# A change to a kernel

A Trainium2 kernel in raw Bass. Each change is traced through the code before it is run; then its result is given, and at the end why.

## The inputs

From the reference program:

~~~python
kernel_name = 'mk_decoder_postln_d1_seqx_r4_c6f8db'
~~~

The reference program's inputs, by name, type and shape:

~~~text
x: float32 [1, 2048, 256]
ctx_1024: float32 [1, 1601, 256]
L0_attn_Wq: float32 [256, 1024]
L0_attn_Wkv: float32 [256, 2048]
L0_attn_Wout: float32 [1024, 256]
L0_attn_b_out: float32 [256]
L0_attn_pos_emb: float32 [64, 64]
L0_xattn_Wq: float32 [256, 256]
L0_xattn_bq: float32 [256]
L0_xattn_Wk: float32 [256, 256]
L0_xattn_bk: float32 [256]
L0_xattn_Wv: float32 [256, 256]
L0_xattn_bv: float32 [256]
L0_xattn_Wo: float32 [256, 256]
L0_xattn_bo: float32 [256]
L0_ffn_U1: float32 [256, 64]
L0_ffn_V1: float32 [64, 1024]
L0_ffn_b1: float32 [1024]
L0_ffn_U2: float32 [1024, 64]
L0_ffn_V2: float32 [64, 256]
L0_ffn_b2: float32 [256]
~~~

## The kernel

This version passes the check below. Parts that the changes do not touch are left out, as marked.

~~~python
import concourse.bass as bass
from concourse import mybir
from contextlib import ExitStack
F32 = mybir.dt.float32
F32R = mybir.dt.float32r
I16 = mybir.dt.int16
I32 = mybir.dt.int32
ALU = mybir.AluOpType
ACT = mybir.ActivationFunctionType
AX = mybir.AxisListType
N, D = 2048, 256
H, C, T = 16, 64, 64
P = 128
NT = N // P
DC = D // P
BANK = 512
PAIRS = NT // 2
G = H * PAIRS
STEP = N // PAIRS
W = 176
BITS = 7
VW = C + 1
# ... lines 23 to 29 stand in the diff
LATE_SLOTS = 10
WINDOW0, WINDOW1 = 3, 6
FIRST = 4
LASTP = G - PAIRS
LASTV = G - NT
M = 1601
MT = (M + P - 1) // P
MR = M - (MT - 1) * P
MB = [(b * BANK, min(BANK, M - b * BANK)) for b in range((M + BANK - 1) // BANK)]
EARLY = 5
def wait_apart(eng, sem, value, waited):
    eng.wait_ge(sem, value)
    eng.sem_inc(waited, 1)
def slots_before(g, late):
    if late:
        return SLOTS0 + SLOTS * LASTP + LATE_SLOTS * (g - LASTP)
    return SLOTS0 + SLOTS * g
class Slots:
    def __init__(self, first=False, proj=True):
        self.turn0 = 0
        self.last = [1, 2, 3, 4]
        at = 6 if first else 5
        self.qk, self.values = at, at + 1
        at += 2 if proj else 0
# ... lines 54 to 62 stand in the diff
    def take(c, n):
        at[0] += c * n
        return flat[:, at[0] - c * n:at[0]].rearrange("p (c n) -> p c n", n=n)
# ... lines 66 to 75 left out
def attention(nc, A):
    x, Wq, Wkv, pos = A["x"], A["L0_attn_Wq"], A["L0_attn_Wkv"], A["L0_attn_pos_emb"]
    ident, attn, satmin, started, waited = A["ident"], A["attn"], A["satmin"], A["ident_ready"], A["waited"]
    with ExitStack() as ctx:
        def sb(name, shape, dt=F32):
            return ctx.enter_context(nc.sbuf_tensor(name, shape, dt))
        def pb(name, shape, dt=F32):
            return ctx.enter_context(nc.psum_tensor(name, shape, dt))
        def sem(name):
# ... lines 85 to 102 stand in the diff
        tanh = sb("tanh", [P, 2, W])
        twoP = sb("twoP", [P, 2, W])
        cut = sb("cut", [P, 2, W])
        rnd = sb("rnd", [P, 2, W])
        flo = rnd
        frac = cut
        dist = sb("dist", [P, 2, W], I16)
        mask = sb("mask", [P, BITS, 2, W], I16)
        z = sb("z", [P, 2, 2, W])
        prod = sb("prod", [P, 2, W])
        corr = prod
        ones = sb("ones", [P, W])
        twos = sb("twos", [P, W])
        ramp = sb("ramp", [P, 2, W])
        posx = cut[:, 0, 0:T]
# ... lines 118 to 121 left out
        Sc = pb("Sc", [P, 4 * BANK])
        near = pb("near", [P, BANK])
        ring = [pb(f"ring{i}", [P, BANK]) for i in range(2)]
        out = pb("out", [P, BANK])
        xs = probs[:, :, :].rearrange("p a (t d) -> p (a t) d", d=D)
        near_win = near[:, 0:2 * (W + T)].rearrange("p (i w) -> p i w", w=W + T)[:, :, 0:W]
        near_E = near[:, 0:2 * (W + T)].rearrange("p (i w) -> p i w", w=W + T)[:, :, W:W + T]
        x_in = [sem(f"x_in{j}") for j in range(NT // 4)]
# ... lines 130 to 135 stand in the diff
        dve_consts = sem("dve_consts")
        ramped = sem("ramped")
        tabled = sem("tabled")
        slot_full = sem("slot_full")
        slot_out = sem("slot_out")
        near_full = sem("near_full")
# ... lines 142 to 151 left out
        scanned = sem("scanned")
        shifted = sem("shifted")
        prod_done = sem("prod_done")
# ... lines 155 to 163 stand in the diff
                 + [f"mask {b}" for b in reversed(range(BITS))]
                 + [f"shift {b}" for b in reversed(range(1, BITS))]
                 + ["fractions", "slopes", "last shift"])
        CH = len(CHAIN)
        @block.sync
        def _(sp):
            for j in range(NT // 4):
                sp.dma_start(xs[:, 4 * j:4 * j + 4, :],
                             x[0, 4 * j * P:4 * (j + 1) * P, :].rearrange("(t p) d -> p t d", p=P))\
# ... lines 173 to 189 stand in the diff
                    sp.dma_start(wv[:, :, :],
                                 Wkv[:, bass.ds((h + 1) // 2 * 2 * C + H * C, 2 * C)]
                                 .rearrange("(c p) n -> p c n", p=P)).then_inc(w_in, 16)
            def load_tile(g):
                sp.dma_start(xv[:, :, :], xT[:, :, bass.ds((g % NT) * P, P)]).then_inc(xv_in, 16)
# ... lines 195 to 258 stand in the diff
            pool.wait_ge(consts, 1)
            nc.gpsimd.iota(rampi[:, :, :], [[0, 2], [-2, W]], base=2 * (W - 1),
                           channel_multiplier=0).then_inc(consts, 1)
            for half in range(2):
                pool.wait_ge(consts, 2 + half)
# ... lines 264 to 292 stand in the diff
                nc.scalar.activation(V[:, 0:2, bass.ds(s * 2, 2), 0:C].rearrange("p e t c -> p t e c"),
                                     ring[1][:, 0:4 * C].rearrange("p (t e c) -> p t e c", c=C, e=2),
                                     ACT.Copy).then_inc(slot_out, 1)
            def values(g, base, k):
                act.wait_ge(slot_full, base + k + 1)
                nc.scalar.activation(V[:, bass.ds((g // NT + 1) % 2 * 2, 2), g % NT, 0:C],
                                     ring[k % 2][:, 0:2 * C].rearrange("p (e c) -> p e c", c=C),
                                     ACT.Copy).then_inc(slot_out, 1)
            def near_tanh(c):
                act.wait_ge(near_full, c + 1)
                nc.scalar.activation(tanh[:, :, :],
                                     near_win, ACT.Tanh, scale=0.5).then_inc(near_out, 1)
# ... lines 305 to 311 stand in the diff
                    near_table(0)
                if s == WINDOW1:
                    act.wait_ge(scanned, 2)
                    near_tanh(1)
            def transposed(u, base, slots):
                for s in range(4):
                    k = slots[s]
                    act.wait_ge(slot_full, base + k + 1)
                    nc.scalar.activation(probsT[:, u, 4 * s:4 * s + 4, :],
                                         ring[k % 2][:, :].rearrange("p (t q) -> p t q", q=P),
                                         ACT.Copy).then_inc(slot_out, 1)
            def scale(g, u, base, k):
# ... lines 324 to 326 left out
                nc.scalar.activation(attn[:, t * 2 + u, bass.ds(h * C, C)], ring[k % 2][:, 0:C], ACT.Copy,
                                     scale=rsum[:, u:u + 1]).then_inc(slot_out, 1)
            def empty_halves(g, u):
                act.wait_ge(out_full, g * 2 + u + 1)
                nc.scalar.activation(halves[:, u, :], out[:, 0:P], ACT.Copy).then_inc(halves_out, 1)
            def exps(g, u):
                act.wait_ge(bias_ready, g * 2 + u + 1)
                for half in range(2):
# ... lines 335 to 341 stand in the diff
                    empty_halves(g - 1, 0)
                    scale(g - 1, 0, base, at.turn0)
                    transposed(1, base, at.last)
                if near:
                    act.wait_ge(corr_done, g + 1)
                    near_table(g + 1)
                exps(g, 0)
# ... lines 349 to 355 stand in the diff
                    scale(g - 1, 1, base, at.turn1)
                transposed(0, base, at.now)
                if far:
# ... lines 359 to 377 stand in the diff
            transposed(1, base, at.last)
            empty_halves(G - 1, 1)
            scale(G - 1, 1, base, 5)
        @block.tensor
        def _(pe):
            pe.wait_ge(started, 2)
            for s in range(8):
# ... lines 385 to 387 left out
                for j in range(4):
                    last = nc.tensor.transpose(ring[s % 2][:, j * P:(j + 1) * P],
# ... lines 390 to 402 stand in the diff
            def project_values(s, base, k, ahead=False):
                if not ahead:
                    pe.wait_ge(xv_in, (s - PAIRS) * 16 + 16)
                pe.wait_ge(slot_out, base + k - 1)
                for i in range(2 if ahead else 1):
                    for c in range(DC):
                        tile = xT[:, c, (2 * s + i) * P:(2 * s + i + 1) * P] if ahead else xv[:, c, :]
                        last = nc.tensor.matmul(ring[k % 2][:, i * 2 * C:(i + 1) * 2 * C],
                                                tile, wv[:, c, :],
# ... lines 412 to 440 stand in the diff
                pe.wait_ge(slot_out, base + k - 1)
                for j in range(4):
                    last = nc.tensor.transpose(ring[k % 2][:, j * P:(j + 1) * P],
                                               probs[:, u, (4 * s + j) * P:(4 * s + j + 1) * P], ident[:, :])
                last.then_inc(slot_full, 1)
            def outputs(g, u, base, slots, empty=True, tiles=range(NT)):
# ... lines 447 to 449 left out
                    wait_apart(pe, v_in, g // PAIRS * 16 + 16, waited)
                for t in tiles:
# ... lines 452 to 458 stand in the diff
            def turn(g, u, base, k):
                pe.wait_ge(halves_out, g * 2 + u + 1)
# ... lines 461 to 472 stand in the diff
                if not first:
                    wait_apart(pe, exp_done, g * 4, waited)
                logits(par, 0, 1)
                if not first:
                    turn(g - 1, 0, base, at.turn0)
                    for s in range(4):
# ... lines 479 to 486 stand in the diff
                    outputs(g - 1, 1, base, at.last, tiles=range(FIRST, NT))
                wait_apart(pe, exp_done, g * 4 + 1, waited)
                logits(par, 1, 0)
                wait_apart(pe, exp_done, g * 4 + 2, waited)
                logits(par, 1, 1)
                if not first:
                    turn(g - 1, 1, base, at.turn1)
                for s in range(4):
                    transposes(0, base, at.now, s)
                if far:
                    pe.wait_ge(near_out, g * 2 + 4)
# ... lines 498 to 521 stand in the diff
            for s in range(4):
                transposes(1, base, at.last, s)
            outputs(G - 1, 1, base, at.last)
            turn(G - 1, 1, base, 5)
        @block.vector
        def _(dve):
# ... lines 528 to 531 left out
            dve.wait_ge(pos_in, 32)
            nc.vector.tensor_scalar(table[:, :], posx[:, ::-1], cut[:, 0, T - 1:T], float(C) ** 0.5,
# ... lines 534 to 540 stand in the diff
            nc.vector.memset(satmin[:, :], 1e30).then_inc(ramped, 1)
            def after_scan(c, step):
                wait_apart(dve, scanned, c * SC + (SCANS.index(step) + 1), waited)
            def after(c, step):
                wait_apart(dve, shifted, c * CH + (CHAIN.index(step) + 1), waited)
# ... lines 546 to 550 left out
            def round_positions(c):
                after_scan(c, "scan 1")
                nc.vector.tensor_scalar(rnd[:, :, :], twoP[:, :, :], 2.0 * T - 3.0, RND2,
# ... lines 554 to 556 left out
            def scan_floors(c):
                after_scan(c, "round")
                for i in range(2):
                    nc.vector.tensor_tensor_scan(flo[:, i, ::-1], twos[:, :], rnd[:, i, ::-1], RND2 - 2.0,
                                                 ALU.add, ALU.min).then_inc(shifted, 1)
            def distances(c):
                after(c, "floor 1")
                nc.vector.tensor_tensor(dist[:, :, :], ramp[:, :, :], flo[:, :, :],
                                        ALU.subtract).then_inc(shifted, 1)
            def masks(c):
                after(c, "distances")
                for b in reversed(range(BITS)):
                    nc.vector.tensor_scalar(mask[:, b, :, :], dist[:, :, :], 2 << b, None,
                                            ALU.bitwise_and).then_inc(shifted, 1)
            def shift(c, b):
                top = b == BITS - 1
                after(c, f"mask {b}" if top else f"shift {b + 1}")
                if top:
                    wait_apart(dve, near_out, c * 2 + 2, waited)
                k = W - (1 << b)
                nc.vector.copy_predicated(z[:, 0, :, 0:k], mask[:, b, :, 0:k],
                                          z[:, 0, :, 1 << b:W]).then_inc(shifted, 1)
            def clamp(c):
                nc.vector.tensor_scalar(cut[:, :, :], twoP[:, :, :], 2.0 * T - 3.0, 1.0,
                                        ALU.min, ALU.add).then_inc(shifted, 1)
            def fractions(c):
                nc.vector.scalar_tensor_tensor(frac[:, :, :], flo[:, :, :], RND2, cut[:, :, :],
                                               ALU.subtract, ALU.subtract).then_inc(shifted, 1)
            def slopes(c):
                after(c, "shift 1")
                nc.vector.tensor_tensor(z[:, 1, :, 1:W], z[:, 0, :, 0:W - 1], z[:, 0, :, 1:W],
                                        ALU.subtract).then_inc(shifted, 1)
            def last_shift(c):
                after(c, "slopes")
                for i in range(2):
                    last = nc.vector.copy_predicated(
                        z[:, :, i, 1:W - 1], mask[:, 0, i, 1:W - 1].unsqueeze(1).broadcast_to([P, 2, W - 2]),
                        z[:, :, i, 2:W])
                last.then_inc(shifted, 1)
            def corrections(c):
                dve.wait_ge(prod_done, c + 1)
                nc.vector.scalar_tensor_tensor(corr[:, :, 1:W], prod[:, :, 1:W], -0.5, z[:, 0, :, 1:W],
                                               ALU.mult, ALU.add).then_inc(corr_done, 1)
            def half_max(g, u, half):
                dve.wait_ge(bank_full, g * 4 + (u * 2 + half + 1))
# ... lines 602 to 624 left out
            def body(g, late=False, first=False, chain=True, scan=True):
                c = g + 1
                base = slots_before(g, late)
                half_max(g, 0, 0)
                if not first:
                    corrections(g)
                add_window(g, 0)
                if chain:
                    scan_floors(c)
                window_max(g, 0)
                bias(g, 0)
                if chain:
                    distances(c)
                if not first:
                    add_halves(g - 1, 1)
                if chain:
                    clamp(c)
                if not first:
                    invert(g - 1, 1, base)
                if chain:
                    masks(c)
                    shift(c, 6)
                    shift(c, 5)
                half_max(g, 1, 0)
                if chain:
                    shift(c, 4)
                add_window(g, 1)
                if chain:
                    shift(c, 3)
                window_max(g, 1)
                if chain:
                    shift(c, 2)
                bias(g, 1)
                if chain:
                    shift(c, 1)
                    fractions(c)
                    slopes(c)
                add_halves(g, 0)
                if scan:
                    scan_positions(c + 1)
                invert(g, 0, None if first else base + (Slots().turn0 + 1))
                if scan:
                    round_positions(c + 1)
                if chain:
                    last_shift(c)
# ... lines 670 to 693 left out
def general_attention(nc, A):
    x, Wq, Wkv, pos = A["x"], A["L0_attn_Wq"], A["L0_attn_Wkv"], A["L0_attn_pos_emb"]
    ident, attn, satmin, waited = A["ident"], A["attn"], A["satmin"], A["waited"]
    with ExitStack() as ctx:
        def sb(name, shape, dt=F32):
            return ctx.enter_context(nc.sbuf_tensor("all_" + name, shape, dt))
        def pb(name, shape, dt=F32):
            return ctx.enter_context(nc.psum_tensor("all_" + name, shape, dt))
        def sem(name):
            return ctx.enter_context(nc.semaphore("all_" + name))
# ... lines 704 to 714 left out
        q_now = sb("q_now", [C, P])
        posx = sb("posx", [C, T])
        table = sb("table", [C, T])
# ... lines 718 to 724 left out
        probsT = sb("probsT", [P, NT, P])
        nbias = sb("nbias", [P, 1])
        rsum = sb("rsum", [P, 1])
        Sc = pb("Sc", [P, 4 * BANK])
        tab = pb("tab", [P, BANK])
        ring = [pb(f"ring{i}", [P, BANK]) for i in range(2)]
# ... lines 731 to 737 left out
        w_in = sem("w_in")
        xv_in = sem("xv_in")
        consts = sem("consts")
        slot_full = sem("slot_full")
        slot_out = sem("slot_out")
# ... lines 743 to 759 left out
        block = ctx.enter_context(nc.Block())
# ... lines 761 to 764 left out
        def _(sp):
            with sp.If(needed(sp) > 0):
# ... lines 767 to 774 left out
                with sp.Fori(0, H) as h:
                    wait_apart(sp, slot_full, h * HEAD + X_SLOTS, waited)
                    for dst, src, lo in ((wq, Wq, 0), (wk, Wkv, 0), (wv, Wkv, H * C)):
                        sp.dma_start(dst[:, :, :], src[:, bass.ds(h * C + lo, C)]
                                     .rearrange("(c p) n -> p c n", p=P)).then_inc(w_in, 16)
                    for s in range(PAIRS):
                        wait_apart(sp, slot_full, h * HEAD + (X_SLOTS + 2 * (N // BANK) + s), waited)
                        sp.dma_start(xv[:, :, :], xT[:, :, s * 2 * P:(s + 1) * 2 * P]).then_inc(xv_in, 16)
        @block.scalar
        def _(act):
            with act.If(needed(act) > 0):
                def empty(n, par, dst, src, **kw):
                    act.wait_ge(slot_full, n + 1)
                    nc.scalar.activation(dst, src, ACT.Copy, **kw).then_inc(slot_out, 1)
                act.wait_ge(consts, 2)
                for s in range(X_SLOTS):
                    half, c = s // 4, s % 4 // 2
                    at = half * N // 2 + s % 2 * BANK
                    empty(s, s % 2, xT[:, c, at:at + BANK], ring[s % 2][:, :])
                with act.Fori(0, H) as h:
                    base = h * HEAD + X_SLOTS
                    for b in range(N // BANK):
                        empty(base + b, b % 2, qT[:, b * BANK:(b + 1) * BANK], ring[b % 2][0:C, :],
                              scale=C ** -0.5)
# ... lines 799 to 803 left out
                    with act.Fori(0, NT) as t:
                        u = h * NT + t
                        act.wait_ge(slot_out, h * HEAD + t * 4 + (X_SLOTS + PROJ))
                        nc.scalar.activation(q_now[:, :], qT[:, bass.ds(t * P, P)], ACT.Copy).then_inc(q_ready, 1)
                        act.wait_ge(logits_full, u + 1)
                        nc.scalar.activation(probs[:, :], Sc[:, :], ACT.Tanh, scale=0.5).then_inc(tanh_done, 1)
                        nc.scalar.activation(etab[:, :], tab[:, 0:T], ACT.Copy).then_inc(etab_done, 1)
# ... lines 811 to 817 left out
        def _(pe):
            pe.wait_ge(sat_done, 1)
            nc.tensor.transpose(out[0:1, 0:P], satrow[:, 0:1], ident[:, :]).then_inc(sat_turned, 1)
            with pe.If(needed(pe) > 0):
                for s in range(X_SLOTS):
                    half, c = s // 4, s % 4 // 2
                    pe.wait_ge(x_in, 16 * half + 16)
                    if s >= 2:
                        pe.wait_ge(slot_out, s - 1)
                    for j in range(4):
                        lo = (s % 2 * 4 + j) * D + c * P
# ... lines 829 to 831 left out
                pe.wait_ge(consts, 4)
                with pe.Fori(0, H) as h:
# ... lines 834 to 852 left out
                    with pe.Fori(0, NT) as t:
# ... lines 854 to 861 left out
                        for s in range(4):
                            wait_apart(pe, slot_out, h * HEAD + t * 4 + (X_SLOTS + PROJ + s - 1), waited)
                            for j in range(4):
                                lo = (4 * s + j) * P
# ... lines 866 to 929 left out
def cross_and_ffn(nc, A, out):
    with ExitStack() as ctx:
        def sb(name, shape, dt=F32):
            return ctx.enter_context(nc.sbuf_tensor(name, shape, dt))
        def pb(name, shape, dt=F32):
            return ctx.enter_context(nc.psum_tensor(name, shape, dt))
        def sem(name):
            return ctx.enter_context(nc.semaphore(name))
        ident, attn, started, waited = A["ident"], A["attn"], A["ident_ready"], A["waited"]
# ... lines 939 to 960 left out
        at = sb("at", [P, KI * P])
# ... lines 962 to 986 left out
        half = sb("half", [P, 1])
# ... lines 988 to 990 left out
        Sc = pb("Sc2", [P, 4 * BANK])
        ring = [pb(f"ring2{i}", [P, BANK]) for i in range(2)]
# ... lines 993 to 1001 left out
        slot_out = sem("slot_out2")
# ... lines 1003 to 1043 left out
        block = ctx.enter_context(nc.Block())
# ... lines 1045 to 1102 left out
            def body(t, X=True, Z=True):
                s = numbered(NORM, ("X" if X else "") + ("Z" if Z else ""))
                base = at_iteration(NORM, t, 0)
                if Z:
                    inverse_deviation(base + s["x2"], 1)
                    pool.wait_ge(x2_done, t)
                    nc.gpsimd.tensor_tensor(x2b[:, :], x2[:, :], b2[:, :], ALU.add).then_inc(x2b_done, 1)
                if X:
                    input_residual(t + 1)
                    inverse_deviation(base + s["x1"], 0)
                    pool.wait_ge(x1_done, t + 2)
                    nc.gpsimd.tensor_tensor(x1b[:, (t + 1) % 2, :], x1[:, :], bo[:, :], ALU.add)\
                        .then_inc(x1b_done, 1)
                if Z:
                    inverse_deviation(base + s["x3"], 2)
# ... lines 1118 to 1128 left out
        def _(act):
# ... lines 1130 to 1143 left out
            for lo, k in VSLOTS:
                rows = MR if lo + k == MT else P
# ... lines 1146 to 1148 left out
            def body(t, stages):
                s = numbered(ORDER, stages)
                base = at_iteration(ORDER, t, CTX_SLOTS) if stages != "Z" else end_of(ORDER, CTX_SLOTS)
                def out_of(name, dst, src, func=ACT.Copy, **kw):
                    empty(base + s[name], dst, src, func, par=s[name] % 2, **kw)
                def chunks(r):
                    return r[:, 0:DC * P].rearrange("p (c q) -> p c q", q=P)
                def quad(r):
                    return r[:, :].rearrange("p (c q) -> p c q", q=P)
                if "Z" in stages:
                    out_of("cnT", cnT[:, :, :], chunks)
                if "X" in stages:
                    for j in range(2):
                        out_of(f"atT{j}", atT[:, 4 * j:4 * j + 4, :], quad)
                if "Y" in stages:
                    act.wait_ge(bias_ready, t + 1)
                    nc.scalar.activation(pr[:, :], Sc[:, 0:M], ACT.Exp, bias=nbias[:, 0:1]).then_inc(exp_done, 1)
                if "Z" in stages:
                    out_of("x2T", x2T[:, :, :], chunks)
                if "Y" in stages:
                    for j in range(2):
                        out_of(f"prT{j}", prT[:, 4 * j:4 * j + 4, :], quad)
                if "Z" in stages:
                    out_of("pT", pT[0:R, :], lambda r: r[0:R, 0:P])
                if "Y" in stages:
                    out_of("prT2", prT[:, 8:12, :], quad)
                    out_of("prT3", prT[0:MR, 12, :], lambda r: r[0:MR, 0:P])
                if "Z" in stages:
                    for j in range(2):
                        out_of(f"h{j}", hT[:, 4 * j:4 * j + 4, :], quad, ACT.Gelu_apprx_tanh)
                if "X" in stages:
                    out_of("x1T", x1T[:, :, :], chunks)
                if "Z" in stages:
                    out_of("qT", qT[:, :], lambda r: r[0:R, 0:P])
                if "X" in stages:
                    act.wait_ge(slot_full, base + s["QT"] + 1)
                    for c in range(DC):
                        last = nc.scalar.activation(QT[:, c, :], ring[s["QT"] % 2][:, c * P:(c + 1) * P],
                                                    ACT.Identity, bias=bq[:, c:c + 1])
                    last.then_inc(slot_out, 1)
# ... lines 1189 to 1196 left out
        def _(pe):
# ... lines 1198 to 1201 left out
            for c in range(DC):
                for b, (lo, w) in enumerate(MB):
                    if n >= 2:
                        pe.wait_ge(slot_out, n - 1)
                    for j in range((w + P - 1) // P):
                        rows = min(P, w - j * P)
# ... lines 1208 to 1221 left out
            for lo, m in VSLOTS:
                pe.wait_ge(slot_out, n - 1)
                for j in range(m):
                    rows = MR if lo + j == MT - 1 else P
# ... lines 1226 to 1232 left out
            def body(t, stages):
# ... lines 1234 to 1251 left out
                def scores(b):
                    lo, w = MB[b]
# ... lines 1254 to 1257 left out
                def four_transposes(name, src, first, count=4, last_rows=P):
                    r = slot(name)
                    for j in range(count):
                        lo = (first + j) * P
# ... lines 1262 to 1313 left out
                def weighted(tiles):
                    for k in tiles:
                        rows = MR if k == MT - 1 else P
# ... lines 1317 to 1366 left out
        def _(dve):
# ... lines 1368 to 1378 left out
            def body(t, stages):
                X, Y, Z = (q in stages for q in "XYZ")
                s = numbered(NORM, stages)
                last_z = stages == "Z"
                base = end_of(NORM, 0) if last_z else at_iteration(NORM, t, 0)
                if Z:
                    dve.wait_ge(x1b_done, t)
                    norm(base + s["x2"], base + s["x2"], 1, y2, x1b[:, (t + 1) % 2, :], x2, x2_done)
                if Y:
                    dve.wait_ge(s_full, t * 4 + 1)
                    bank_max(0)
                if Z:
                    scaled(base + s["x2"], 1, y2, x2, x2_done)
                if Y:
                    for b in range(1, 4):
                        dve.wait_ge(s_full, t * 4 + (b + 1))
                        bank_max(b)
                    dve.wait_ge(maxed, t * 4 + 4)
                    nc.vector.tensor_reduce(nbias[:, 0:1], mx[:, :], AX.X, ALU.max, negate=True)\
                        .then_inc(bias_ready, 1)
                if X:
                    dve.wait_ge(xb_done, t + 2)
                    norm(base + s["x1"], base + s["x1"], 0, y1, xb[:, :], x1, x1_done)
                    if not (isinstance(t, int) and t < 0):
                        dve.wait_ge(x1b_done, t + 1)
                    scaled(base + s["x1"], 0, y1, x1, x1_done)
                if Y:
                    dve.wait_ge(acc_full, t + 1)
                    nc.vector.reciprocal(rs[:, :], acc[:, D:D + 1]).then_inc(rs_done, 1)
                    dve.wait_ge(rs_done, t + 1)
                    nc.vector.scalar_tensor_tensor(cn[:, :], acc[:, 0:D], rs[:, 0:1], bv[:, :],
                                                   ALU.mult, ALU.add).then_inc(cn_done, 1)
                if Z:
                    dve.wait_ge(x2b_done, t)
                    norm(base + s["x3"], base + s["x3"], 2, y3, x2b[:, :], res, res_done)
                    if not (isinstance(t, int) and t == 1):
                        dve.wait_ge(stored, (t - 1) * 16)
                    scaled(base + s["x3"], 2, y3, res, res_done)
            def bank_max(b):
                lo, w = MB[b]
# ... lines 1419 to 1427 left out
def layer(nc, A, out):
    ctx = ExitStack()
    with ctx:
        def sb(name, shape, dt=F32):
            return ctx.enter_context(nc.sbuf_tensor(name, shape, dt))
        A["attn"] = sb("attn", [P, NT, H * C])
        A["xT"] = sb("xT", [P, DC, N])
        A["ctx_in"] = ctx.enter_context(nc.semaphore("ctx_in"))
        A["ident"] = ident = sb("ident", [P, P])
        A["satmin"] = sb("satmin", [P, 2])
        A["waited"] = ctx.enter_context(nc.semaphore("waited"))
        A["ident_ready"] = ident_ready = ctx.enter_context(nc.semaphore("ident_ready"))
# ... lines 1440 to 1467 left out
~~~

## The check

Each version is built for the chip and then run in the instruction-level simulator with its race detector on. The run must end, and the outputs must be finite and agree with the reference within bounds. A version can fail by a data race, a semaphore race, a deadlock, NaN or inf, wrong values, a read of memory that it has not written, or a refusal by the build. The simulator fills memory that was never written with NaN and refuses most reads of bytes that still belong to an earlier tile.

## Change 1, to the kernel above

~~~diff
--- before.py
+++ after.py
@@ -23,7 +23,7 @@
 RND2 = 1.5 * 2.0 ** 24
 TAIL = N - W
 HALF = N // 2
-QK = HALF + T
+NTAB = N + T
 SATURATED = 2.0 * T - 3.0
 SLOTS0 = 8 + 2 * PAIRS - 6
 SLOTS = 12
@@ -54,9 +54,6 @@
         self.turn1 = at
         at += 0 if first else 1
         self.now = [at, at + 1, at + 2, at + 3]
-def token_tile(ct):
-    bank, i = ct // 4, ct % 4
-    return 2 * (bank // 2 * 4 + bank % 2 + i // 2 * 2) + i % 2
 def early_parts(A):
     flat = A["xT"][:, :, :].rearrange("p c n -> p (c n)")
     at = [0]
@@ -85,18 +82,22 @@
             return ctx.enter_context(nc.semaphore(name))
         xT = A["xT"]
         xv = sb("xv", [P, DC, P])
-        wqk = sb("wqk", [P, DC, 3 * C])
+        wqk = sb("wqk", [P, DC, 2 * C])
         wv = sb("wv", [P, DC, 2 * C])
-        qk = sb("qk", [P, 2, 2, QK])
-        qk_scale = sb("qk_scale", [P, 2])
+        kk = sb("kk", [P, 2, NTAB], F32R)
+        q2 = sb("q2", [P, 2, N], F32R)
+        full = sb("full", [P, STEP])
+        hi = sb("hi", [P, STEP], F32R)
+        lo = sb("lo", [P, STEP], F32R)
+        qk_scale = sb("qk_scale", [P, 1])
         V = sb("V", [P, 4, NT, C])
         V_now = sb("V_now", [P, NT, C])
         halves = sb("halves", [P, 2, P])
         fold = sb("fold", [P, C])
         sums = sb("sums", [P, 2, 2])
         rowsum = sb("rowsum", [P, 2])
-        q_far = sb("q_far", [P, 2 * P])
-        q_now = sb("q_now", [P, 2 * P])
+        q_far = sb("q_far", [P, 2, 2 * P], F32R)
+        q_now = sb("q_now", [P, 2, 2 * P], F32R)
         probs = sb("probs", [P, 2, N])
         probsT = sb("probsT", [P, 2, NT, P])
         table = sb("table", [P, T])
@@ -130,6 +131,9 @@
         pos_in = sem("pos_in")
         w_in = sem("w_in")
         xv_in = sem("xv_in")
+        moved = sem("moved")
+        hi_done = sem("hi_done")
+        lo_done = sem("lo_done")
         far_in = sem("far_in")
         now_in = sem("now_in")
         consts = sem("consts")
@@ -155,9 +159,6 @@
         corr_done = sem("corr_done")
         block = ctx.enter_context(nc.Block())
         UNIT = 3
-        def queries(h, odd, block):
-            half = slice(0, C) if odd else slice(C, P)
-            return qk[half, h % 2, int(odd), bass.ds(block // 2 * STEP, STEP)]
         SCANS = ["scan 0", "scan 1", "round"]
         SC = len(SCANS)
         CHAIN = (["floor 0", "floor 1", "distances", "cut"]
@@ -173,17 +174,27 @@
                     .then_inc(x_in[j], 16)
             for half in range(2):
                 sp.dma_start(cut[half * C:(half + 1) * C, 0, 0:T], pos[:, :]).then_inc(pos_in, 16)
-            def load_far(g, odd):
+            def load_queries(dst, g, landed):
                 h, t = g // PAIRS, g % PAIRS
-                sp.dma_start(q_far[C:P, :], queries(h, odd, t)).then_inc(far_in, 16)
-            def load_now(g, odd):
-                h, t = g // PAIRS, g % PAIRS
-                sp.dma_start(q_now[0:C, :], queries(h, odd, t)).then_inc(now_in, 16)
-                sp.dma_start(q_now[C:P, :], queries(h, odd, t)).then_inc(now_in, 16)
+                at = bass.ds(t * STEP, STEP)
+                for part in range(2):
+                    src = q2[part * C:(part + 1) * C, h % 2, at].bitcast(F32)
+                    for half in range(2):
+                        sp.dma_start(dst[half * C:(half + 1) * C, part, :].bitcast(F32), src).then_inc(landed, 16)
+            def load_far(g):
+                load_queries(q_far, g, far_in)
+            def load_now(g):
+                load_queries(q_now, g, now_in)
+            def move(s):
+                h, b = s // PAIRS, (s + 7) % PAIRS
+                at = bass.ds(b * STEP, STEP)
+                for part, src in enumerate((hi, lo)):
+                    rows = slice(part * C, (part + 1) * C)
+                    sp.dma_start(q2[rows, h % 2, at].bitcast(F32), src[0:C, :].bitcast(F32)).then_inc(moved, 16)
+                    sp.dma_start(kk[rows, h % 2, at].bitcast(F32), src[C:P, :].bitcast(F32)).then_inc(moved, 16)
             def weights(h, values=True):
-                for part in range(2):
-                    sp.dma_start(wqk[:, :, part * 2 * C:part * 2 * C + C],
-                                 Wq[:, bass.ds(h * C, C)].rearrange("(c p) n -> p c n", p=P)).then_inc(w_in, 16)
+                sp.dma_start(wqk[:, :, 0:C],
+                             Wq[:, bass.ds(h * C, C)].rearrange("(c p) n -> p c n", p=P)).then_inc(w_in, 16)
                 sp.dma_start(wqk[:, :, C:2 * C],
                              Wkv[:, bass.ds(h * C, C)].rearrange("(c p) n -> p c n", p=P)).then_inc(w_in, 16)
                 if values:
@@ -195,64 +206,62 @@
             weights(0)
             sp.wait_ge(slot_out, 8)
             load_tile(0)
-            sp.wait_ge(slot_out, 8 + 3)
-            load_far(0, False)
-            load_now(0, False)
-            sp.wait_ge(slot_out, 8 + 5)
-            sp.wait_ge(near_full, 1)
-            load_far(1, True)
+            for s in range(PAIRS):
+                sp.wait_ge(lo_done, s + 1)
+                move(s)
+                if s == 1:
+                    sp.wait_ge(moved, 2 * 64)
+                    load_far(0)
+                    load_now(0)
+                if s == 4:
+                    sp.wait_ge(moved, 5 * 64)
+                    sp.wait_ge(near_full, 1)
+                    load_far(1)
             sp.wait_ge(slot_full, 8 + 2 * PAIRS)
             weights(1)
             def load_values(g):
                 sp.dma_start(V_now[:, :, :], V[:, (g // PAIRS) % 4, :, :]).then_inc(v_in, 16)
             sp.wait_ge(slot_out, 8 + 2 * PAIRS)
             load_values(0)
-            def body(g, odd, late=False, first=False, tile=True, far=True, head=False):
+            def body(g, late=False, first=False, tile=True, far=True, head=False):
                 base = slots_before(g, late)
+                if far:
+                    wait_apart(sp, near_full, g + 2, waited)
+                    wait_apart(sp, moved, (G if late else g + 4) * 64, waited)
+                    load_far(g + 2)
                 if head:
                     wait_apart(sp, out_full, g * 2, waited)
                     load_values(g)
-                if far:
-                    wait_apart(sp, near_full, g + 2, waited)
-                    wait_apart(sp, slot_out, 8 + 2 * PAIRS if first else base - 4, waited)
-                    load_far(g + 2, odd)
                 if tile:
                     wait_apart(sp, slot_full, base + Slots(first).values + 1, waited)
                     load_tile(g + 1)
+                if not late:
+                    wait_apart(sp, lo_done, g + (PAIRS + 1), waited)
+                    move(g + PAIRS)
                 wait_apart(sp, bank_full, g * 4 + 4, waited)
-                load_now(g + 1, not odd)
-            body(0, False, first=True)
-            body(1, True)
-            with sp.Fori(2, PAIRS, 2) as g:
-                body(g, False)
-                body(g + 1, True)
+                load_now(g + 1)
+            body(0, first=True)
+            with sp.Fori(1, PAIRS) as g:
+                body(g)
             weights(2)
             with sp.Fori(1, LASTV // PAIRS - 1) as h:
-                body(h * PAIRS, False, head=True)
-                body(h * PAIRS + 1, True)
-                with sp.Fori(2, PAIRS, 2) as t:
-                    body(h * PAIRS + t, False)
-                    body(h * PAIRS + t + 1, True)
+                body(h * PAIRS, head=True)
+                with sp.Fori(1, PAIRS) as t:
+                    body(h * PAIRS + t)
                 weights(h + 2)
-            body(LASTV - PAIRS, False, head=True)
-            body(LASTV - PAIRS + 1, True)
-            with sp.Fori(LASTV - PAIRS + 2, LASTV, 2) as g:
-                body(g, False)
-                body(g + 1, True)
+            body(LASTV - PAIRS, head=True)
+            with sp.Fori(LASTV - PAIRS + 1, LASTV) as g:
+                body(g)
             weights(H - 1, values=False)
-            body(LASTV, False, tile=False, head=True)
-            body(LASTV + 1, True, tile=False)
-            with sp.Fori(LASTV + 2, LASTP, 2) as g:
-                body(g, False, tile=False)
-                body(g + 1, True, tile=False)
+            body(LASTV, tile=False, head=True)
+            with sp.Fori(LASTV + 1, LASTP) as g:
+                body(g, tile=False)
             sp.wait_ge(slot_full, slots_before(LASTP - 1, False) + Slots().values + 1)
             load_early(sp, A, A["ctx_in"])
-            body(LASTP, False, late=True, tile=False, head=True)
-            body(LASTP + 1, True, late=True, tile=False)
-            with sp.Fori(LASTP + 2, G - 2, 2) as g:
-                body(g, False, late=True, tile=False)
-                body(g + 1, True, late=True, tile=False)
-            body(G - 2, False, late=True, tile=False, far=False)
+            body(LASTP, late=True, tile=False, head=True)
+            with sp.Fori(LASTP + 1, G - 2) as g:
+                body(g, late=True, tile=False)
+            body(G - 2, late=True, tile=False, far=False)
         @block.gpsimd
         def _(pool):
             nc.gpsimd.memset(fold[:, :], 0.0).then_inc(consts, 1)
@@ -264,29 +273,44 @@
                 nc.gpsimd.affine_select(out=fold[:, :], in_=fold[:, :], compare_op=ALU.not_equal, fill=1.0,
                                         base=-half * C, pattern=[[-1, C]], channel_multiplier=1).then_inc(consts, 1)
             pool.wait_ge(consts, 4)
-            for odd in range(2):
-                of_q, of_k = (slice(0, C), slice(C, P)) if odd else (slice(C, P), slice(0, C))
-                nc.gpsimd.memset(qk_scale[of_q, odd:odd + 1], C ** -0.5).then_inc(consts, 1)
-                nc.gpsimd.memset(qk_scale[of_k, odd:odd + 1], 1.0).then_inc(consts, 1)
-            def body(c):
+            nc.gpsimd.memset(qk_scale[0:C, :], C ** -0.5).then_inc(consts, 1)
+            nc.gpsimd.memset(qk_scale[C:P, :], 1.0).then_inc(consts, 1)
+            def remainder(s, beside=None):
+                pool.wait_ge(hi_done, s + 1)
+                if beside is not None:
+                    pool.wait_ge(moved, s * 64)
+                    wait_apart(pool, shifted, beside * CH + (CHAIN.index("shift 5") + 1), waited)
+                elif s:
+                    pool.wait_ge(moved, s * 64)
+                nc.gpsimd.tensor_tensor(lo[:, :], full[:, :], hi[:, :].bitcast(F32),
+                                        ALU.subtract).then_inc(lo_done, 1)
+            def slope_product(c):
                 pool.wait_ge(shifted, c * CH + CH)
                 nc.gpsimd.tensor_tensor(prod[:, :, 1:W], frac[:, :, 1:W], z[:, 1, :, 1:W],
                                         ALU.mult).then_inc(prod_done, 1)
-            with pool.Fori(0, G) as c:
-                body(c)
+            for s in range(PAIRS):
+                remainder(s)
+            slope_product(0)
+            with pool.Fori(0, LASTP) as g:
+                remainder(g + PAIRS, g + 1)
+                slope_product(g + 1)
+            with pool.Fori(LASTP, G - 1) as g:
+                slope_product(g + 1)
         @block.scalar
         def _(act):
             for s in range(8):
                 act.wait_ge(slot_full, s + 1)
                 nc.scalar.activation(xT[:, s % 2, s // 2 * BANK:(s // 2 + 1) * BANK], ring[s % 2][:, :],
                                      ACT.Copy).then_inc(slot_out, 1)
-            act.wait_ge(consts, 8)
+            act.wait_ge(consts, 6)
             act.wait_ge(dve_consts, 3)
-            def project(s, odd, base, k, alone=False):
-                h, b = s // PAIRS, (s + 7) % PAIRS
+            def project(s, base, k, alone=False):
                 act.wait_ge(slot_full, base + k + 1)
-                nc.scalar.activation(qk[:, h % 2, int(odd), bass.ds(b // 2 * STEP, STEP)], ring[k % 2][:, 0:STEP],
-                                     ACT.Copy, scale=qk_scale[:, int(odd):int(odd) + 1])\
+                if not (isinstance(s, int) and s == 0):
+                    act.wait_ge(lo_done, s)
+                    wait_apart(act, moved, s * 64, waited)
+                nc.scalar.activation(hi[:, :], ring[k % 2][:, 0:STEP], ACT.Copy, scale=qk_scale[:, :]).then_inc(hi_done, 1)
+                nc.scalar.activation(full[:, :], ring[k % 2][:, 0:STEP], ACT.Copy, scale=qk_scale[:, :])\
                     .then_inc(slot_out, 2 if alone else 1)
             def first_values(s, base):
                 act.wait_ge(slot_full, base + 2)
@@ -305,7 +329,7 @@
             def near_table(c):
                 nc.scalar.activation(z[:, 0, :, W - T:W], near_E, ACT.Copy).then_inc(near_out, 1)
             for s in range(PAIRS):
-                project(s, s % 2 == 0, 8 + s * 2, 0)
+                project(s, 8 + s * 2, 0)
                 first_values(s, 8 + s * 2)
                 if s == WINDOW0:
                     near_tanh(0)
@@ -335,7 +359,7 @@
                     cols = slice(half * 2 * BANK, (half + 1) * 2 * BANK)
                     nc.scalar.activation(probs[:, u, cols], Sc[:, cols], ACT.Exp, bias=nbias[:, u:u + 1],
                                          accum_out=sums[:, u, half:half + 1]).then_inc(exp_done, 1)
-            def body(g, odd, late=False, first=False, proj=True, val=True, far=True, near=True):
+            def body(g, late=False, first=False, proj=True, val=True, far=True, near=True):
                 base = slots_before(g, late)
                 at = Slots(first, proj)
                 if not first:
@@ -349,7 +373,7 @@
                 if not first:
                     empty_halves(g - 1, 1)
                 if proj:
-                    project(g + PAIRS, not odd, base, at.qk, alone=not val)
+                    project(g + PAIRS, base, at.qk, alone=not val)
                 if val:
                     values(g, base, at.values)
                 if not first:
@@ -359,19 +383,15 @@
                     act.wait_ge(scanned, g * SC + (SC + 2))
                     near_tanh(g + 2)
                 exps(g, 1)
-            body(0, False, first=True)
-            body(1, True)
-            with act.Fori(2, LASTV, 2) as g:
-                body(g, False)
-                body(g + 1, True)
-            with act.Fori(LASTV, LASTP, 2) as g:
-                body(g, False, val=False)
-                body(g + 1, True, val=False)
-            with act.Fori(LASTP, G - 2, 2) as g:
-                body(g, False, late=True, proj=False, val=False)
-                body(g + 1, True, late=True, proj=False, val=False)
-            body(G - 2, False, late=True, proj=False, val=False, far=False)
-            body(G - 1, True, late=True, proj=False, val=False, far=False, near=False)
+            body(0, first=True)
+            with act.Fori(1, LASTV) as g:
+                body(g)
+            with act.Fori(LASTV, LASTP) as g:
+                body(g, val=False)
+            with act.Fori(LASTP, G - 2) as g:
+                body(g, late=True, proj=False, val=False)
+            body(G - 2, late=True, proj=False, val=False, far=False)
+            body(G - 1, late=True, proj=False, val=False, far=False, near=False)
             base, at = slots_before(G, True), Slots(proj=False)
             empty_halves(G - 1, 0)
             scale(G - 1, 0, base, at.turn0)
@@ -390,13 +410,12 @@
                                                xs[:, s // 2 * 4 + j, s % 2 * P:(s % 2 + 1) * P],
                                                ident[:, :])
                 last.then_inc(slot_full, 1)
-            def project(s, odd, base, k, weights_at, alone=False):
+            def project(s, base, k, weights_at, alone=False):
                 b = (s + 7) % PAIRS
                 pe.wait_ge(w_in, weights_at)
                 pe.wait_ge(slot_out, base + k - 1)
-                at = 0 if odd else C
                 for c in range(DC):
-                    last = nc.tensor.matmul(ring[k % 2][:, 0:STEP], wqk[:, c, at:at + 2 * C],
+                    last = nc.tensor.matmul(ring[k % 2][:, 0:STEP], wqk[:, c, :],
                                             xT[:, c, bass.ds(b * STEP, STEP)],
                                             start=c == 0, stop=c == DC - 1)
                 last.then_inc(slot_full, 2 if alone else 1)
@@ -412,29 +431,30 @@
                                                 start=c == 0, stop=c == DC - 1)
                 last.then_inc(slot_full, 1)
             def window(c, par):
-                pe.wait_ge(far_in, c * 16 + 16)
+                pe.wait_ge(far_in, c * 64 + 64)
                 for i in range(2):
-                    last = nc.tensor.matmul(near[:, i * (W + T):(i + 1) * (W + T)], q_far[C:P, i * P:(i + 1) * P],
-                                            qk[C:P, par, 1, HALF - W:QK], start=True, stop=True)
+                    for part in range(2):
+                        last = nc.tensor.matmul(near[:, i * (W + T):(i + 1) * (W + T)],
+                                                q_far[:, part, i * P:(i + 1) * P], kk[:, par, TAIL:NTAB],
+                                                start=part == 0, stop=part == 1)
                 last.then_inc(near_full, 1)
             pe.wait_ge(consts, 4)
             pe.wait_ge(slot_out, 8)
             for s in range(PAIRS):
-                project(s, s % 2 == 0, 8 + s * 2, 0, 64)
+                project(s, 8 + s * 2, 0, 48)
                 project_values(s, 8 + s * 2, 1, ahead=True)
                 if s == WINDOW0:
-                    pe.wait_ge(tabled, 2)
+                    pe.wait_ge(tabled, 3)
                     window(0, 0)
                 if s == WINDOW1:
                     pe.wait_ge(near_out, 2)
                     window(1, 0)
             def logits(par, u, half):
-                cols = slice(half * BANK, (half + 1) * BANK)
-                for r in range(2):
-                    rows = slice(r * C, (r + 1) * C)
-                    bank = half * 2 + r
-                    last = nc.tensor.matmul(Sc[:, bank * BANK:(bank + 1) * BANK], q_now[rows, u * P:(u + 1) * P],
-                                            qk[rows, par, r, cols], start=True, stop=True)
+                for bank in (half * 2, half * 2 + 1):
+                    cols = slice(bank * BANK, (bank + 1) * BANK)
+                    for part in range(2):
+                        last = nc.tensor.matmul(Sc[:, cols], q_now[:, part, u * P:(u + 1) * P], kk[:, par, cols],
+                                                start=part == 0, stop=part == 1)
                 last.then_inc(bank_full, 1)
             def transposes(u, base, slots, s):
                 k = slots[s]
@@ -452,7 +472,7 @@
                     if t % 4 == 0:
                         pe.wait_ge(slot_out, base + slots[t // 4] + 1)
                     half = t % 2 * C
-                    last = nc.tensor.matmul(out[half:half + C, 0:P], V_now[:, token_tile(t), :], probsT[:, u, t, :],
+                    last = nc.tensor.matmul(out[half:half + C, 0:P], V_now[:, t, :], probsT[:, u, t, :],
                                             start=t < 2, stop=t >= NT - 2)
                 if tiles[-1] == NT - 1:
                     last.then_inc(out_full, 1)
@@ -461,12 +481,11 @@
                 pe.wait_ge(slot_out, base + k - 1)
                 nc.tensor.matmul(ring[k % 2][:, 0:C], halves[:, u, :], fold[:, :],
                                  start=True, stop=True).then_inc(slot_full, 1)
-            def body(g, odd, par, late=False, first=False, proj=True, val=True, far=True, far_par=None):
+            def body(g, par, late=False, first=False, proj=True, val=True, far=True, far_par=None):
                 base = slots_before(g, late)
                 at = Slots(first, proj)
-                pe.wait_ge(now_in, g * 32 + 32)
-                if first:
-                    pe.wait_ge(slot_out, 8 + 2 * PAIRS)
+                pe.wait_ge(now_in, g * 64 + 64)
+                wait_apart(pe, moved, (g // PAIRS * PAIRS + PAIRS) * 64, waited)
                 if not first:
                     wait_apart(pe, exp_done, g * 4 - 1, waited)
                 logits(par, 0, 0)
@@ -479,8 +498,8 @@
                         transposes(1, base, at.last, s)
                     outputs(g - 1, 1, base, at.last, tiles=range(FIRST))
                 if proj:
-                    weights_at = (g // PAIRS) * 64 + 128 if val else H * 64 - 16
-                    project(g + PAIRS, not odd, base, at.qk, weights_at, alone=not val)
+                    weights_at = (g // PAIRS) * 48 + 96 if val else H * 48 - 16
+                    project(g + PAIRS, base, at.qk, weights_at, alone=not val)
                 if val:
                     project_values(g + PAIRS, base, at.values)
                 if not first:
@@ -498,24 +517,22 @@
                     window(g + 2, par if far_par is None else far_par)
                 outputs(g, 0, base, at.now, empty=not first)
             def head(at, par, start=0, **kw):
-                with pe.Fori(start, PAIRS - 2, 2) as t:
-                    body(at + t, False, par, **kw)
-                    body(at + t + 1, True, par, **kw)
+                with pe.Fori(start, PAIRS - 2) as t:
+                    body(at + t, par, **kw)
                 if "late" in kw:
                     return
-                body(at + PAIRS - 2, False, par, far_par=1 - par, **kw)
-                body(at + PAIRS - 1, True, par, far_par=1 - par, **kw)
-            body(0, False, 0, first=True)
-            body(1, True, 0)
-            head(0, 0, start=2)
+                body(at + PAIRS - 2, par, far_par=1 - par, **kw)
+                body(at + PAIRS - 1, par, far_par=1 - par, **kw)
+            body(0, 0, first=True)
+            head(0, 0, start=1)
             with pe.Fori(1, H - 3, 2) as h:
                 head(h * PAIRS, 1)
                 head(h * PAIRS + PAIRS, 0)
             head(LASTV - PAIRS, 1)
             head(LASTV, 0, val=False)
             head(LASTP, 1, late=True, proj=False, val=False)
-            body(G - 2, False, 1, late=True, proj=False, val=False, far=False)
-            body(G - 1, True, 1, late=True, proj=False, val=False, far=False)
+            body(G - 2, 1, late=True, proj=False, val=False, far=False)
+            body(G - 1, 1, late=True, proj=False, val=False, far=False)
             base, at = slots_before(G, True), Slots(proj=False)
             pe.wait_ge(exp_done, 4 * G)
             turn(G - 1, 0, base, at.turn0)
@@ -534,7 +551,12 @@
                                     ALU.subtract, ALU.mult).then_inc(tabled, 1)
             dve.wait_ge(tabled, 1)
             for par in range(2):
-                last = nc.vector.tensor_copy(qk[C:P, par, 1, HALF:QK], table[C:P, :])
+                last = nc.vector.tensor_copy(kk[:, par, N:NTAB], table[:, :])
+            last.then_inc(tabled, 1)
+            dve.wait_ge(tabled, 2)
+            for par in range(2):
+                last = nc.vector.tensor_tensor(kk[C:P, par, N:NTAB], table[C:P, :], kk[C:P, par, N:NTAB].bitcast(F32),
+                                               ALU.subtract)
             last.then_inc(tabled, 1)
             dve.wait_ge(consts, 2)
             nc.vector.tensor_scalar(ramp[:, :, :], rampi[:, :, :], RND2, None, ALU.add).then_inc(ramped, 1)
~~~

### Trace

1. Hunks in diff order.
 - Constants: `QK` becomes `NTAB = N + T` = 2112, and `token_tile` goes.
 - Buffers: `wqk` shrinks to `[P, DC, 2*C]`. `qk` is replaced by `kk`, `q2`, `full`, `hi`, `lo`. `q_far` and `q_now` gain a part dimension and become F32R.
 - Semaphores: `moved`, `hi_done`, `lo_done` are added, and `queries` goes.
 - SP: `load_queries`, `move` and `weights` with three DMAs. The prologue moves the blocks, and the bodies lose `odd`.
 - Pool: two scale memsets instead of four, plus `remainder` and `slope_product`.
 - ACT: `project` writes `hi`, then `full`. Its loops change.
 - PE: `window` and `logits` use two parts. `outputs` reads `V_now[:, t, :]`. Waits on `far_in`, `now_in` and `w_in` are renumbered, and one on `moved` is added.
 - DVE: `kk[:, par, N:NTAB]` is filled in two passes, so `tabled` reaches 3.

2. Space. Added per partition: `kk` 16896, `q2` 16384, three STEP buffers 3072, and `q_far` plus `q_now` 2048 more. Removed: `qk` 17408, 512 of `wqk`, and 4 of `qk_scale`. Net growth is 20476 bytes. The visible buffers of this phase (`attn` 65536, `xT`, `V`, `probs`, `probsT` 16384 each, and the smaller ones) come to about 200 KB against roughly 212992 usable. A margin above 10 KB remains, although lines 118 to 121 are unseen. No overflow is shown.

3. Is the split algebra right? `hi` rows 0:C are scaled q and rows C:P are k, as `wqk` columns 0:C are Wq and C:2C are Wk. `move` puts hi in rows 0:C and lo in rows C:P of both `q2` and `kk`. `load_queries` copies q part `part` to both halves of `dst`. Part 0 then gives q_hi·(k_hi + k_lo), and part 1 gives q_lo·(k_hi + k_lo). The sum is the full product.

4. PSUM flags. In `logits`, each bank gets `start=part == 0` and then an accumulating matmul, one bank at a time. In `window`, both i halves share bank `near`. The start of i=1 clears the bank's bits only after i=0's two matmuls are finished. The Trainium skill's PSUM page says that only bits are cleared, not data, so i=0 keeps its sum. Each width is 240 or 512 columns, within one bank.

5. Table. The first pass copies `table` rounded to all rows. `dve.wait_ge(tabled, 2)` precedes `table - kk` on rows C:P. Both SBUF inputs start at partition 64, the same quadrant. PE waits `tabled, 3` before window 0. This is ordered.

6. Weights count. Head 0 gives 4 DMAs: Wq, Wk, Wv and whatever further line `weights` has. The printed body shows one Wq, one Wk and one pair of values, so 3·16 = 48, which fits `project(..., 48)`. Afterwards `(g // PAIRS) * 48 + 96` is 96 for g=0, after `weights(1)`. The "4" above is wrong: it is 3. The last head without values gives H·48 − 16, which matches.

7. Prologue liveness. ACT `project(1)` waits `lo_done` 1 and `moved` 64. SP at s=0 waits `lo_done` 1 and issues `move(0)`. At s=1 SP waits `moved` 128 and loads query block 0, which `b=(1+7)%8=0` has just moved. PE at s=3 waits `far_in` 64, then window 0 reads `kk` from 1872, in block 7, moved by s=0. SP at s=4 waits `near_full` 1, which comes from PE at s=3 without needing `move(5)`. `load_far(1)` needs block 1, from s=2. There is no cycle.

8. Who writes each byte that `remainder(s)` reads? It reads `full[:, :]` and `hi[:, :]`. The writers are in ACT `project`, in this order: `nc.scalar.activation(hi...)...then_inc(hi_done, 1)`, followed by `nc.scalar.activation(full...)` with `.then_inc(slot_out, ...)`. Does Pool wait for the second one? Its only waits are `pool.wait_ge(hi_done, s + 1)`, `moved` at s*64, and in the loop `shifted`.
 - s=0: `hi_done` becomes 1 when the `hi` activation finishes. The `full` activation is behind it on the same ACT queue and can still be running. Pool waits on nothing else and starts reading `full`, for which this is the first write.
 - s=1: `moved` 64 belongs to `move(0)`. ACT itself waited on that before writing `hi`, so it says nothing of `full` for s=1.
 - Middle, g=20: `hi_done` 29 and `moved` 28*64 are likewise both met before `full` is written. `shifted` up to "shift 5" of chain 21 is DVE progress, with no wait on that slot's `slot_out` in the printed lines that would stand behind it.
 
 Could strict FIFO on ACT rescue it? FIFO puts `hi` before `full`, which is the wrong direction. A completion increment attached to `hi` covers `hi` and its predecessors, not its successor. Nothing in `remainder` waits on `slot_out`. The ACT write of `full` and the Pool read of `full` are unordered, on the very first trip.

9. The reverse edge: ACT's next write to `full` waits `lo_done, s`, so that direction is closed. `hi` and `lo` being overwritten while the DMAs read them is closed by `moved` s*64 on ACT and on Pool.

10. Steady state. SP body g waits `lo_done` g+9, and Pool waits "shift 5" of chain g+1, which DVE body g reaches after `corrections(g)`. That needs `slope_product(g)`, earlier on Pool. ACT's wait on `moved` (g+8)*64 is served by SP body g−1. Moves total 8+120 = 128, so PE's last wait of 8192 is met. For reuse of `kk`, `project(g + PAIRS)` on PE follows all logits of g−1, so the old head's reads precede the move. No hang is found.

11. Build rules. The DMAs bitcast both sides to F32, so no cast is asked of a HWDGE queue. Pool touches only SBUF. Matmul operands are F32R on both sides. The Trainium skill does not say more about who must produce F32R data, so no refusal is argued.

12. Weighing. The unordered read of `full` is certain in structure and comes at slot 0. It could also surface as a read of unwritten NaN bytes, since the first `full` write is in flight then, but the cause is an ACT write and a Pool read that nothing orders. The forecast is a data race on `full`.

Verdict before the run: it fails with a data race (chance of passing: 4 in 100).

### Result

The version failed with a data race.

~~~text
RaceCondition: Single-core race (core 0)
READ(full) without proper synchronization with prior op WRITE(full) which is Activation instruction #10, but this READ is only synchronized with Activation instructions through #9.
Prior Instruction I-1086 : ACT Activation out=[dt.float32@full_set:[[256, 128], [1, 256]]] in=[dt.float32@ring0_set:[[512, 128], [1, 256]], 0, dt.float32@qk_scale_set:[[1, 128], [1, 1]], 0] func=ActivationFunctionType.Copy  update:S[slot_out]++1
Current Instruction I-997 :  PL TensorTensor wait:S[hi_done]>=1 out=[dt.float32r@lo_set:[[256, 128], [1, 256]]] in=[dt.float32@full_set:[[256, 128], [1, 256]], dt.float32@hi_set:[[256, 128], [1, 256]]] op=AluOpType.subtract  update:S[lo_done]++1
~~~

## Trying a fix

Step 8 found this. `hi_done` belongs to Activation #9, which writes `hi`; I-1086 is #10, the write of `full` that raises `slot_out`; Pool's I-997 waits only for `hi_done` 1. The signal must cover both, so `full` comes first and `hi` is copied from it after its `slot_out` increment.

~~~diff
--- before.py
+++ after.py
@@ -310,7 +310,8 @@
                     act.wait_ge(lo_done, s)
                     wait_apart(act, moved, s * 64, waited)
-                nc.scalar.activation(hi[:, :], ring[k % 2][:, 0:STEP], ACT.Copy, scale=qk_scale[:, :]).then_inc(hi_done, 1)
                 nc.scalar.activation(full[:, :], ring[k % 2][:, 0:STEP], ACT.Copy, scale=qk_scale[:, :])\
                     .then_inc(slot_out, 2 if alone else 1)
+                act.wait_ge(slot_out, base + k + 1)
+                nc.scalar.activation(hi[:, :], full[:, :], ACT.Copy).then_inc(hi_done, 1)
             def first_values(s, base):
                 act.wait_ge(slot_full, base + 2)
~~~

`hi_done` now stands behind both writes, and the ring is released only after its sole read. The new wait asks for the count that the `full` write brings: 9 for slot 0, 25 for g=0, and base + 6 afterwards, where `alone` jumps to base + 7. No count or buffer changes, and the new wait asks only for the increment of ACT's own `full` write just before it, so no cycle is added. The remaining risk is a fault hidden behind slot 0, such as F32R handling or a later `moved` order. A pass is likelier than not. Chance of passing: 77 in 100.

The patched version passed the check.

The run confirms that `hi_done` behind both writes clears the check in every slot; it was not run on a chip. The patch cures the fault: `hi_done`, for which Pool waits, now rises only after the write of `full` has ended. The ring's sole read also ends before `slot_out` releases it. ACT now waits for `full` to land before it starts `hi`, which reads it. Another place to mend was Pool's `remainder`, with an added wait on `slot_out` and a separate count for g=0.

## Why change 1 failed

The rule comes from the message's wording and from the Trainium skill's PSUM page, on engine-attached updates: an increment covers its own instruction and, on ACT's strict FIFO, the earlier ones, not a later one.

Before the change `project` wrote only `qk`, that write carried `slot_out`, and SP waited on that count before its loads. Pool read no output of `project`.

A chip could be harmed too: engines run independently, and Pool can read old or half-written `full` (not run on a chip).

The trace in hindsight. The forecast before the run was right. Step 8 decided it: the same buffer, the same pair of engines and the same first slot as the message. Step 6 opens with "Head 0 gives 4 DMAs" and corrects it itself to 3, 3·16 = 48. Recounts hold: net growth 20476 bytes, 128 moves giving 8192, `lo_done` at g+9. Step 2's margin rests on unseen lines. The pass of the patched version settles, for the simulator and the build, the doubts about space, hangs and F32R rules in steps 2, 10 and 11. Step 12's alternative of a NaN read was not what was reported first.

To carry over. When one engine writes two buffers and another reads both behind a single semaphore, check that the count it waits for can be reached only after both writes have ended; where one increment serves for both on an in-order engine, one on the earlier write does not do, while one on the later write, or on a later compute instruction of that engine, does. If reordering moves a release ahead of a remaining read of the source, check that the source's next writer waits for that read, or take the second copy from the first buffer, behind a wait for it.
